# A change to a kernel

A Trainium2 kernel in raw Bass. Each change is traced through the code before it is run; then its result is given, and at the end why.

## The inputs

The reference program's inputs, by name, type and shape:

~~~text
x: float32 [32, 64, 128]
ctx_1024: float32 [32, 64, 128]
L0_xattn_Wq: float32 [128, 128]
L0_xattn_Wk: float32 [128, 128]
L0_xattn_Wv: float32 [128, 128]
L0_xattn_Wo: float32 [128, 128]
L0_ffn_gate_w: float32 [8, 128]
L0_ffn_experts_gate_up: float32 [8, 352, 128]
L0_ffn_experts_down: float32 [8, 128, 176]
L0_ffn_shared_gate_w: float32 [352, 128]
L0_ffn_shared_up_w: float32 [352, 128]
L0_ffn_shared_down_w: float32 [128, 352]
L0_ffn_shared_expert_gate_w: float32 [1, 128]
L1_xattn_Wq: float32 [128, 128]
L1_xattn_bq: float32 [128]
L1_xattn_Wk: float32 [128, 128]
L1_xattn_bk: float32 [128]
L1_xattn_Wv: float32 [128, 128]
L1_xattn_bv: float32 [128]
L1_ffn_w1: float32 [128, 512]
L1_ffn_b1: float32 [512]
L1_ffn_w2: float32 [512, 128]
L1_ffn_b2: float32 [128]
~~~

## The kernel

This version passes the check below. Parts that the changes do not touch are left out, as marked.

~~~python
from contextlib import ExitStack
import numpy as np
import concourse.bass as bass
from concourse import mybir
F32 = mybir.dt.float32
F32R = mybir.dt.float32r
I32 = mybir.dt.int32
ALU = mybir.AluOpType
ACT = mybir.ActivationFunctionType
AX_X = mybir.AxisListType.X
P = 128
BATCH, SEQ = 32, 64
NT = BATCH * SEQ // P
NPAIR = NT // 2
PW = 2 * P
HEADS, HD = 16, 8
NEXP, TOPK = 8, 2
INTER = 176
SHARED = 352
UNITS = NEXP + SHARED // INTER
UW = 2 * INTER
HC = -(-UNITS * INTER // P)
HPAD = HC * P
FF = 512
FC = FF // P
EPS = 1e-5
SCALE0 = HD ** -0.5
REPEAT0 = 3
QUANT = 256.0
KNOT = 64
W_Q0, W_K0, W_K1, W_Q1, W_V, W_UP = 0, 128, 256, 384, 512, 768
W_DOWN = W_UP + FF
W_GATE = W_DOWN + FF
W_EARLY = W_UP
NGATE = 10
W_COLS = W_GATE + NGATE
C_ID, C_WO, C_BV, C_MASK, C_TRI, C_ONES = 0, 128, 256, 384, 388, 452
C_BQ = C_ONES + 64
C_BK, C_B1 = C_BQ + 1, C_BQ + 2
C_COLS = C_B1 + FC + 1
ROUTE_STEPS = 14
def pair(g):
    return bass.ds(g * PW, PW)
def one(t):
    return bass.ds(t, 1)
def after(step, n):
    return not isinstance(step, int) or step >= n
def inside(step, n):
    return not isinstance(step, int) or 0 <= step < n
def steps(eng, first, lo, hi, stop, step):
    for k in range(first, lo):
        step(k, k % 2, k // 2)
    with eng.Fori(lo // 2, hi // 2) as r:
        for s in range(2):
            step(r * 2 + s, s, r)
    for k in range(hi, stop):
        step(k, k % 2, k // 2)
def bank_of(i, u):
    return (i * UNITS + u) % 4
def silu_of(i, v):
    return (i * (UNITS // 2) + v) % 2
class Steps:
    def __init__(self, eng, sem, base=0):
        self.eng, self.sem, self.n = eng, sem, base
    def did(self, ins):
        ins.then_inc(self.sem, 1)
        self.n = self.n + 1
    def wait(self):
        self.eng.wait_ge(self.sem, self.n)
def two_layers(nc, x_d, ctx_d, w_d, gu_d, down_d, const_d, out_d):
    with ExitStack() as ctx:
        def sb(name, shape, dt=F32):
            return ctx.enter_context(nc.sbuf_tensor(name, shape, dt))
        def sem(name):
            return ctx.enter_context(nc.semaphore(name))
# ... lines 76 to 94 left out
        AR = 2 * HC * PW
        arena_r = sb("arena_r", [P, AR], F32R)
        AF = 20864
        arena_f = sb("arena_f", [P, AF])
        def carve(arena, sizes):
            at, out = 0, []
            for n in sizes:
                out.append(arena[:, at:at + n])
                at += n
            assert at <= arena.shape[1]
            return out
# ... lines 106 to 115 left out
        ctxT = ctxT_.rearrange("p (s n) -> p s n", s=2)
        wraw = prob_[:, 0:W_COLS]
        ctx_hi_, ctx_lo_ = carve(arena_r, [4 * PW, 4 * PW])
        ctx_hi = ctx_hi_.rearrange("p (s b r n) -> p s b r n", s=2, b=4, r=2)
        ctx_lo = ctx_lo_.rearrange("p (s b r n) -> p s b r n", s=2, b=4, r=2)
        rowmax = sb("rowmax", [P, 2, 4, 4])
        hT_hi, hT_lo = (a.rearrange("p (c n) -> p c n", c=HC) for a in carve(arena_r, [HC * PW] * 2))
        hid_, act_, yT, lgT = carve(arena_f, [2 * HPAD, 2 * 2 * INTER, PW, PW])
        hid = hid_.rearrange("p (s n) -> p s n", s=2)
        silu = act_.rearrange("p (s u n) -> p s u n", s=2, u=2)
        gl = sb("gl", [P, 2, 16])
        gd = sb("gd", [P, 2, 12])
        ge = sb("ge", [P, 2, 12])
        gp = sb("gp", [P, 2, 8])
        beats = sb("beats", [P, 2, 8, 8])
        ties = sb("ties", [P, 2, 8, 8])
        rank = sb("rank", [P, 2, 8])
        wexp = sb("wexp", [P, 2, 2, UNITS])
        q1T_, k1s_, pd_, pblk_, pT_ = carve(arena_f[:, 5504:], [2 * PW, 2 * PW, 2 * P, 2 * PW, 2 * PW])
        q1T = q1T_.rearrange("p (s n) -> p s n", s=2)
# ... lines 136 to 157 left out
        ps = ctx.enter_context(nc.psum_tensor("ps", [P, 8, 512], F32))
        S = {}
# ... lines 160 to 172 left out
        """.split():
            S[name] = sem(name)
        def hold(eng, name, value):
            eng.wait_ge(S[name], value)
            eng.sem_inc(S["held"], 1)
        def split3(pe, out, w, m_hi, m_lo, n=P, first=True):
            pe.matmul(out, w_hi[:, w:w + n], m_hi, start=first, stop=False)
            pe.matmul(out, w_lo[:, w:w + n], m_hi, start=False, stop=False)
            return pe.matmul(out, w_hi[:, w:w + n], m_lo, start=False, stop=True)
# ... lines 182 to 201 left out
        def _(pe):
# ... lines 203 to 205 left out
            def project(g, s):
                pe.wait_ge(S["xn_ready"], g + 1)
                pe.wait_ge(S["xT_lo_ready"], g + 1)
                pe.wait_ge(S["xT_hi_ready"], g + 1)
                for i in range(2):
                    mm = pe.transpose(ps[:, 0, i * P:(i + 1) * P], xn[:, s, i, :], ident)
                mm.then_inc(S["xT_done"], 1)
                pe.wait_ge(S["ctx_hi_ready"], g + 1)
                pe.wait_ge(S["ctx_lo_ready"], g + 1)
                pe.wait_ge(S["k0_kept"], g + 1)
                split3(pe, ps[:, 2, 0:PW], W_K0, ctx_hi[:, s, :, 0], ctx_lo[:, s, :, 0]).then_inc(S["k0_done"], 1)
                pe.wait_ge(S["k1_kept"], g + 1)
                split3(pe, ps[:, 3, 0:PW], W_K1, ctx_hi[:, s, :, 0], ctx_lo[:, s, :, 0]).then_inc(S["k1_done"], 1)
                pe.wait_ge(S["v0_kept"], 2 * g + 2)
                pe.wait_ge(S["v1_kept"], 2 * g + 2)
                for i in range(2):
                    for b in range(2):
                        at = (s * 4 + 2 * i + b) * P
                        hi, lo = ctx_hi_[:, at:at + P], ctx_lo_[:, at:at + P]
                        o = ps[:, 4 + 2 * s + i, b * PW:(b + 1) * PW]
                        pe.matmul(o, hi, w_hi[:, W_V:W_V + PW], start=True, stop=False)
                        pe.matmul(o, hi, w_lo[:, W_V:W_V + PW], start=False, stop=False)
                        mm = pe.matmul(o, lo, w_hi[:, W_V:W_V + PW], start=False, stop=True)
                    mm.then_inc(S["v_done"], 1)
                pe.wait_ge(S["xT_lo_ready"], g + 2)
                pe.wait_ge(S["xT_hi_ready"], g + 2)
                pe.wait_ge(S["q_kept"], g + 1)
                split3(pe, ps[:, 1, 0:PW], W_Q0, xT_hi[:, s], xT_lo[:, s]).then_inc(S["q_done"], 1)
            with pe.Fori(0, NPAIR // 2) as r:
                for s in range(2):
                    project(r * 2 + s, s)
            def scores(t, s):
                pe.wait_ge(S["k_staged"], t + 1)
                pe.wait_ge(S["q_staged"], t + 1)
                if after(t, 1):
                    pe.wait_ge(S["diff_ready"], t)
                for h4 in range(4):
                    rows = slice(32 * h4, 32 * h4 + 32)
                    for b in range(2):
                        mm = pe.matmul(ps[b * SEQ:(b + 1) * SEQ, h4, 0:256],
                                       q_st[rows, s, b * SEQ:(b + 1) * SEQ],
                                       kexp_[rows, (2 * s + b) * 256:(2 * s + b + 1) * 256], start=True, stop=True)
                mm.then_inc(S["scores_done"], 1)
            def turn(t, s):
                pe.wait_ge(S["exp_done"], t + 1)
                for half in range(2):
                    if after(t, 1):
                        pe.wait_ge(S["probT_kept"], 2 * t - 1 + half)
                    for c in range(4):
                        cc = 4 * half + c
                        mm = pe.transpose(ps[:, 4 + half, c * P:(c + 1) * P],
                                          prob[:, s, cc * P:(cc + 1) * P], ident)
                    mm.then_inc(S["probT_done"], 1)
            def values(t, s):
                pe.wait_ge(S["probT_kept"], 2 * t + 2)
                pe.wait_ge(S["vblk_staged"], 2 * t + 2)
                if after(t, 1):
                    pe.wait_ge(S["oT_ready"], t)
                for b in range(2):
                    q = slice(b * SEQ, (b + 1) * SEQ)
                    for kind in range(2):
                        for par in range(2):
                            for j in range(4):
                                w = vblk[:, s, b, 2 * j + par] if kind == 0 else ones32[:, par]
                                at = kind * P + b * SEQ
                                mm = pe.matmul(ps[32 * j:32 * j + 32, 6, at:at + SEQ], w,
                                               probT[:, s, 2 * j + par, q], start=(par == 0), stop=(par == 1))
                mm.then_inc(S["pv_done"], 1)
            def out_proj(t, s):
                pe.wait_ge(S["oT_ready"], t + 1)
                if after(t, 1):
                    pe.wait_ge(S["x1_ready"], t)
                pe.matmul(ps[:, 7, 0:P], oT[:, s], woT, start=True, stop=True).then_inc(S["wo_done"], 1)
            def attend(t, s, _):
                if inside(t, NT):
                    scores(t, s)
                if not after(t, 1):
                    pe.wait_ge(S["v0_kept"], NT + 4)
                    pe.wait_ge(S["v1_kept"], NT + 4)
                if inside(t - 1, NT):
                    turn(t - 1, 1 - s)
                if inside(t - 2, NT):
                    values(t - 2, s)
                if inside(t - 3, NT):
                    out_proj(t - 3, 1 - s)
            for name, n in (("xT_hi_ready", NPAIR + 1), ("xT_lo_ready", NPAIR + 1), ("k0_kept", NPAIR + 1),
                            ("k1_kept", NPAIR + 1), ("q_kept", NPAIR + 1)):
                pe.wait_ge(S[name], n)
            steps(pe, 0, 4, NT, NT, attend)
            def route_turn(g, s, bank=7):
                pe.wait_ge(S["gxn_ready"], g + 1)
                if after(g, 1):
                    pe.wait_ge(S["gl_diff"], 2 * g)
                for i in range(2):
                    mm = pe.transpose(ps[:, bank, i * P:(i + 1) * P], xn[:, s, i, :], ident)
                mm.then_inc(S["gxT_done"], 1)
            def route_logits(g, s, bank=7):
                pe.wait_ge(S["gxT_hi"], g + 1)
                pe.wait_ge(S["gxT_lo"], g + 1)
                split3(pe, ps[0:NGATE, bank, PW:2 * PW], W_GATE, xT_hi[:, s], xT_lo[:, s], NGATE).then_inc(S["glT_done"], 1)
            def route_back(g, bank=7):
                hold(pe, "glT_kept", g + 1)
                for i in range(2):
                    mm = pe.transpose(ps[:, bank, i * 16:i * 16 + NGATE], lgT[0:NGATE, i * P:(i + 1) * P],
                                      const[0:NGATE, C_ID:C_ID + NGATE])
                mm.then_inc(S["gl_done"], 1)
            def unit(t, s, i, u):
                n = t * UNITS + u
                if after(t, 1) or u >= 4:
                    pe.wait_ge(S["hid_ready"], n - 3)
                for k, (a, b) in enumerate(((xT_hi, gu_hi), (xT_hi, gu_lo), (xT_lo, gu_hi))):
                    mm = pe.matmul(ps[:, bank_of(i, u), 0:UW], a[:, s, i * P:(i + 1) * P], b[:, u * UW:(u + 1) * UW],
                                   start=(k == 0), stop=(k == 2))
                mm.then_inc(S["unit_done"], 1)
            def hid_turn(t, i, q):
                if q == 0:
                    pe.wait_ge(S["hid_ready"], (t + 1) * UNITS)
                m = t * 4 + q
                if after(t, 1) or q >= 2:
                    pe.wait_ge(S["hT_lo_ready"], m - 1)
                for c in range(4 * q, min(4 * q + 4, HC)):
                    mm = pe.transpose(ps[:, 4 + q % 2, (c % 4) * P:(c % 4 + 1) * P], hid[:, i, c * P:(c + 1) * P], ident)
                mm.then_inc(S["hT_done"], 1)
# ... lines 329 to 338 left out
            def down_back(g):
                pe.wait_ge(S["yT_kept"], g + 1)
                for i in range(2):
                    mm = pe.transpose(ps[:, 6, PW + i * P:PW + (i + 1) * P], yT[:, i * P:(i + 1) * P], ident)
                mm.then_inc(S["y_done"], 1)
            def moe(g, s, _):
                last = not inside(g + 1, NPAIR)
                for u in range(UNITS):
                    unit(g * 2, s, 0, u)
                    if u % 2 == 1 and u < 9 and after(g, 1):
                        hid_turn(g * 2 - 1, 1, u // 2)
                    if u == 0 and not last:
                        route_turn(g + 1, 1 - s)
                    if u == 5 and not last:
                        route_logits(g + 1, 1 - s)
                if not last:
                    route_back(g + 1)
                if after(g, 1):
                    down(g - 1)
                for u in range(UNITS):
                    unit(g * 2 + 1, s, 1, u)
                    if u % 2 == 1 and u < 9:
                        hid_turn(g * 2, 0, u // 2)
                    if u == 2 and after(g, 1):
                        down_back(g - 1)
            pe.wait_ge(S["w_hi_ready"], 2)
            pe.wait_ge(S["w_lo_ready"], 2)
            pe.wait_ge(S["diff_ready"], NT)
            route_turn(0, 0, 3)
            attend(NT, 0, NT // 2)
# ... lines 369 to 376 left out
            def hid_turns(q):
                hid_turn(NT - 1, 1, q)
                hid_turn(NT - 1, 1, q + 1)
            def q1_turn(g, s):
                pe.wait_ge(S["axn_ready"], g + 1)
                if after(g, 2):
                    pe.wait_ge(S["axT_lo"], g - 1)
                for i in range(2):
                    mm = pe.transpose(ps[:, s, i * P:(i + 1) * P], xn[:, s, i, :], ident)
                mm.then_inc(S["axT_done"], 1)
            def q1_proj(g, s):
                pe.wait_ge(S["axT_hi"], g + 1)
                pe.wait_ge(S["axT_lo"], g + 1)
                if after(g, 1):
                    pe.wait_ge(S["aq_kept"], g)
                split3(pe, ps[:, 7, 0:PW], W_Q1, xT_hi[:, s], xT_lo[:, s]).then_inc(S["aq_done"], 1)
# ... lines 393 to 403 left out
            def p1_turn(g, s):
                pe.wait_ge(S["aexp_done"], g + 1)
                if after(g, 1):
                    pe.wait_ge(S["apT_kept"], g)
                for i in range(2):
                    mm = pe.transpose(ps[:, 4, i * P:(i + 1) * P], pblk[:, s, i], ident)
                mm.then_inc(S["apT_done"], 1)
            def values1(g, s):
                pe.wait_ge(S["apT_kept"], g + 1)
                if after(g, 2):
                    pe.wait_ge(S["x3_ready"], 2 * (g - 1))
                for i in range(2):
                    mm = pe.matmul(ps[:, 5 + s, i * P:(i + 1) * P], p1T[:, s, i], v1[:, g * 2 + i], start=True, stop=True)
                mm.then_inc(S["ao_done"], 1)
# ... lines 418 to 434 left out
            down_back(NPAIR - 1)
            pe.wait_ge(S["x2_ready"], NT)
            steps(pe, 0, 2, NPAIR - 2, NPAIR - 1, attend1)
            def ff_up(g, s):
# ... lines 439 to 464 left out
            def ff_back(g, s):
                pe.wait_ge(S["oq_ready"], g + 1)
                for i in range(2):
                    mm = pe.transpose(ps[:, 5 + s, PW + i * P:PW + (i + 1) * P], oq[:, s, i * P:(i + 1) * P], ident)
                mm.then_inc(S["fo_done"], 1)
            def feed(g, s, _):
                if inside(g + 2, NPAIR):
                    ff_up(g + 2, s)
                if inside(g - 2, NPAIR):
                    ff_back(g - 2, s)
                if inside(g - 1, NPAIR):
                    ff_down(g - 1, 1 - s)
# ... lines 477 to 486 left out
        def _(act):
# ... lines 488 to 490 left out
            act.sem_inc(S["v0_kept"], 4)
# ... lines 492 to 495 left out
            def context_high(g, s, half):
                act.wait_ge(S[f"ctx_in{s}"], 16 * (half + 1))
                if after(g, 2):
                    act.wait_ge(S["v_done"], 2 * (g - 1))
                src = ctxT[:, s].rearrange("p (b n) -> p b n", b=4).unsqueeze(2).broadcast_to([P, 4, 2, SEQ])
                act.copy(ctx_hi[:, s], src).then_inc(S["ctx_hi_ready"], 1)
            def keep_projections(g, s, half):
# ... lines 503 to 511 left out
                for i in range(2):
                    act.wait_ge(S["v_done"], 2 * g + i + 1)
                    src = ps[:, 4 + 2 * s + i, :].rearrange("p (b n) -> p b n", b=2)[:, :, 0:P]
                    act.copy(v0dup[:, bass.ds(g * 4 + 2 * i, 2), :], src).then_inc(S["v0_kept"], 1)
                act.wait_ge(S["q_done"], g + 1)
                act.copy(q0T[:, pair(g)], ps[:, 1, 0:PW]).then_inc(S["q_kept"], 1)
# ... lines 518 to 522 left out
            steps(act, 1, 2, NPAIR - 2, NPAIR, keep_projections)
            def keep_turned(t, s):
                for half in range(2):
                    act.wait_ge(S["probT_done"], 2 * t + half + 1)
                    if half == 0 and after(t, 2):
                        act.wait_ge(S["pv_done"], t - 1)
                    act.copy(probT[:, s, 4 * half:4 * half + 4].rearrange("p c n -> p (c n)"),
                             ps[:, 4 + half, :]).then_inc(S["probT_kept"], 1)
            def exps(t, s):
                act.wait_ge(S["diff_ready"], t + 1)
                act.activation(prob[:, s], prob[:, s], ACT.Exp, scale=SCALE0).then_inc(S["exp_done"], 1)
            def split_high(t):
                n, m = UNITS * UW // NT, HC * P // NT
                act.copy(gu_hi[:, bass.ds(t * n, n)], gu_raw[:, bass.ds(t * n, n)])
                act.copy(down_hi[:, bass.ds(t * m, m)], down_raw[:, bass.ds(t * m, m)]).then_inc(S["w_high"], 1)
            def stage_q(t, s):
                if after(t, 2):
                    act.wait_ge(S["scores_done"], t - 1)
                act.copy(q_st[:, s], q0T[:, bass.ds(t * P, P)]).then_inc(S["q_staged"], 1)
            act.wait_ge(S["q_kept"], NPAIR + 1)
            stage_q(0, 0)
            stage_q(1, 1)
            act.wait_ge(S["gu_in"], 16)
            act.wait_ge(S["down_in"], 16)
            def attend(t, s, _):
                if inside(t - 1, NT):
                    keep_turned(t - 1, 1 - s)
                if inside(t, NT):
                    exps(t, s)
                if inside(t + 2, NT):
                    stage_q(t + 2, s)
                if inside(t, NT):
                    split_high(t)
            steps(act, 0, 4, NT - 2, NT, attend)
            def route_high(g, s, bank=7):
                act.wait_ge(S["gxT_done"], g + 1)
                act.copy(xT_hi[:, s], ps[:, bank, 0:PW]).then_inc(S["gxT_hi"], 1)
            def route_keep(g, bank=7):
                act.wait_ge(S["glT_done"], g + 1)
                act.copy(lgT[0:NGATE, :], ps[0:NGATE, bank, PW:2 * PW]).then_inc(S["glT_kept"], 1)
            def route_exp(g):
                act.wait_ge(S["gl_diff"], 2 * g + 2)
                act.activation(ge[:, :, 0:10], gd[:, :, 0:10], ACT.Exp).then_inc(S["gexp_done"], 1)
            def silus(t, i, v):
                act.wait_ge(S["unit_done"], t * UNITS + 2 * v + 2)
                m = t * (UNITS // 2) + v
                if after(t, 1) or v >= 2:
                    act.wait_ge(S["hid_ready"], 2 * m - 2)
                b = bank_of(i, 2 * v)
                act.activation(silu[:, silu_of(i, v)], ps[:, b:b + 2, 0:INTER], ACT.Silu).then_inc(S["silu_done"], 1)
            def keep_high(t, i, q):
                act.wait_ge(S["hT_done"], t * 4 + q + 1)
                n = min(4, HC - 4 * q)
                act.copy(hT_hi[:, 4 * q:4 * q + n, i * P:(i + 1) * P],
                         ps[:, 4 + q % 2, 0:n * P].rearrange("p (c n) -> p c n", c=n)).then_inc(S["hT_hi_ready"], 1)
            def keep_y(g):
                act.wait_ge(S["down_done"], g + 1)
                act.copy(yT, ps[:, 6, 0:PW]).then_inc(S["yT_kept"], 1)
            def moe(g, s, _):
                last = not inside(g + 1, NPAIR)
                for v in range(UNITS // 2):
                    silus(g * 2, 0, v)
                    if v < 4 and after(g, 1):
                        keep_high(g * 2 - 1, 1, v)
                    if v == 0 and not last:
                        route_high(g + 1, 1 - s)
                    if v == 4 and not last:
                        route_keep(g + 1)
                if not last:
                    route_exp(g + 1)
                if after(g, 1):
                    keep_y(g - 1)
                for v in range(UNITS // 2):
                    silus(g * 2 + 1, 1, v)
                    if v < 4:
                        if v == 0 and after(g, 1):
                            act.wait_ge(S["down_done"], g)
                        keep_high(g * 2, 0, v)
            route_high(0, 0, 3)
            attend(NT, 0, NT // 2)
            act.wait_ge(S["vblk_staged"], 2 * NT)
            route_keep(0, 3)
            route_exp(0)
            steps(act, 0, 2, NPAIR - 2, NPAIR, moe)
            def q1_high(g, s):
                act.wait_ge(S["axT_done"], g + 1)
                act.copy(xT_hi[:, s], ps[:, s, 0:PW]).then_inc(S["axT_hi"], 1)
            def q1_keep(g, s):
                act.wait_ge(S["aq_done"], g + 1)
                act.activation(q1T[:, s], ps[:, 7, 0:PW], ACT.Identity,
                               bias=const[:, C_BQ:C_BQ + 1]).then_inc(S["aq_kept"], 1)
            def exps1(g, s):
                act.wait_ge(S["adiff"], g + 1)
                act.wait_ge(S["pblk_zero"], 1)
                for b in range(2):
                    rows = slice(b * SEQ, (b + 1) * SEQ)
                    e = act.activation(pblk[rows, s, :, b * SEQ:(b + 1) * SEQ], pdiff[rows, s], ACT.Exp)
                e.then_inc(S["aexp_done"], 1)
            def keep_p1T(g, s):
                act.wait_ge(S["apT_done"], g + 1)
                act.copy(p1T[:, s].rearrange("p t k -> p (t k)"), ps[:, 4, 0:PW]).then_inc(S["apT_kept"], 1)
            def attend1(g, s, _):
                if inside(g + 2, NPAIR):
                    q1_high(g + 2, s)
                if inside(g, NPAIR):
                    keep_p1T(g, s)
                if inside(g + 1, NPAIR):
                    exps1(g + 1, 1 - s)
                if inside(g + 2, NPAIR):
                    q1_keep(g + 2, s)
# ... lines 633 to 642 left out
            def ff_high(g, s):
                act.wait_ge(S["fxT_done"], g + 1)
                act.copy(xT_hi[:, s], ps[:, 7, 0:PW]).then_inc(S["fxT_hi"], 1)
            def ff_n(g, s):
                for c in range(FC):
                    if c % 2 == 0:
                        act.wait_ge(S["up_done"], g * 4 + c + 2)
                    if c == 0 and after(g, 2):
                        act.wait_ge(S["frac_ready"], g - 1)
                    act.activation(n_i[:, s, c * PW:(c + 1) * PW], ps[:, 2 * s + c // 2, (c % 2) * PW:(c % 2 + 1) * PW],
                                   ACT.Identity, bias=b_q[:, c:c + 1], scale=QUANT).then_inc(S["n_ready"], 1)
            def ff_gelu(g, s):
                act.wait_ge(S["base_ready"], g + 1)
                if after(g, 2):
                    act.wait_ge(S["y_ready"], g - 1)
                act.activation(g_lo[:, s], base_i[:, s], ACT.Gelu, scale=1 / QUANT).then_inc(S["glo_done"], 1)
                act.activation(g_hi[:, s], base_i[:, s], ACT.Gelu, scale=1 / QUANT,
                               bias=quarter[:]).then_inc(S["ghi_done"], 1)
            def ff_yhigh(g, s):
                act.wait_ge(S["y_ready"], g + 1)
                if after(g, 2):
                    act.wait_ge(S["fd_done"], g - 1)
                act.copy(yq_hi[:, s].rearrange("p c n -> p (c n)"), y_i[:, s]).then_inc(S["yq_hi_ready"], 1)
            def ff_out(g, s):
                act.wait_ge(S["fd_done"], g + 1)
                act.wait_ge(S["fo_done"], g + 1)
                act.activation(oq_i[:, s], ps[:, 5 + s, 0:PW], ACT.Identity,
                               bias=b_q[:, FC:FC + 1]).then_inc(S["oq_int"], 1)
# ... lines 671 to 686 left out
        def _(dve):
            dve.sem_inc(S["xT_lo_ready"], 1)
            dve.sem_inc(S["v1_kept"], 4)
# ... lines 690 to 692 left out
            def split_weights_low(cols, n):
                dve.wait_ge(S["w_hi_ready"], n)
                dve.tensor_tensor(w_lo[:, cols], wraw[:, cols], w_hi[:, cols].bitcast(F32),
                                  ALU.subtract).then_inc(S["w_lo_ready"], 1)
            def stats(t, g, i, norm):
                dve.bn_stats(moments[:, i], x[:, t, :]).then_inc(S[f"moments{norm}"], 1)
                hold(dve, f"rstd{norm}", g + 1)
                hold(dve, f"moments{norm}", t + 1)
                dve.bn_aggr(meanvar[:, i], moments[:, i]).then_inc(S[f"stats{norm}"], 1)
            def pair_stats(g, norm):
                for i in range(2):
                    dve.bn_stats(moments[:, i], x[:, g * 2 + i, :]).then_inc(S[f"moments{norm}"], 1)
                hold(dve, f"rstd{norm}", g + 1)
                hold(dve, f"moments{norm}", 2 * g + 2)
                for i in range(2):
                    dve.bn_aggr(meanvar[:, i], moments[:, i]).then_inc(S[f"stats{norm}"], 1)
            def normalise(g, s, ready, rstd_name):
                dve.wait_ge(S[rstd_name], g + 2)
                for i in range(2):
                    t = g * 2 + i
                    n = dve.tensor_scalar(xn[:, s, i], x[:, t, :], mean[:, one(t)], rstd[:, one(t)],
                                          ALU.subtract, ALU.mult)
                n.then_inc(S[ready], 1)
            def low_part(out, src, high, done):
                return dve.tensor_tensor(out, src, high.bitcast(F32), ALU.subtract).then_inc(S[done], 1)
            def keep_projections(g, s, _):
                if inside(g, NPAIR):
# ... lines 720 to 731 left out
            def keep_values(g, s):
                for i in range(2):
                    dve.wait_ge(S["v0_kept"], 2 * g + i + 5)
                    for b in range(2):
                        rows = slice(b * SEQ, (b + 1) * SEQ)
                        o = dve.tensor_tensor(v1[rows, g * 2 + i, :],
                                              ps[rows, 4 + 2 * s + i, b * PW + P:(b + 1) * PW],
                                              bv_rows[rows], ALU.add)
                    o.then_inc(S["v1_kept"], 1)
            dve.wait_ge(S["x_in"], 16)
            keep_projections(-2, 0, -1)
            split_weights_low(slice(0, W_EARLY), 1)
            dve.wait_ge(S["const_in"], 16)
            dve.tensor_scalar(b_q[:], const[:, C_B1:C_B1 + FC + 1], QUANT, None, ALU.mult).then_inc(S["b_scaled"], 1)
            keep_projections(-1, 1, -1)
            dve.wait_ge(S["x_rest_in"], 16)
            keep_projections(0, 0, 0)
            split_weights_low(slice(W_EARLY, W_COLS), 2)
            steps(dve, 1, 2, NPAIR - 2, NPAIR, keep_projections)
            def diffs(t, s):
                dve.wait_ge(S["scores_done"], t + 1)
                sc = ps[:, 0:4, 0:256].rearrange("p a (j k) -> p a j k", k=SEQ)
                dve.tensor_reduce(rowmax[:, s], sc, AX_X, ALU.max).then_inc(S["rowmax_ready"], 1)
                dve.wait_ge(S["rowmax_ready"], t + 1)
                if after(t, 2):
                    dve.wait_ge(S["probT_done"], 2 * t - 2)
                m = rowmax[:, s].unsqueeze(3).broadcast_to([P, 4, 4, SEQ])
                d = prob[:, s].rearrange("p (a j k) -> p a j k", a=4, j=4)
                dve.tensor_tensor(d, sc, m, ALU.subtract).then_inc(S["diff_ready"], 1)
            def heads_out(t, s):
                dve.wait_ge(S["pv_done"], t + 1)
                dve.reciprocal(rden, ps[:, 6, P:2 * P]).then_inc(S["rden_ready"], 1)
                dve.wait_ge(S["rden_ready"], t + 1)
                if after(t, 2):
                    dve.wait_ge(S["wo_done"], t - 1)
                dve.scalar_tensor_tensor(out=oT[:, s], in0=ps[:, 6, 0:P], scalar=float(REPEAT0),
                                         in1=rden, op0=ALU.mult, op1=ALU.mult).then_inc(S["oT_ready"], 1)
            def add_x(t, g, i):
                dve.wait_ge(S["wo_done"], t + 1)
                dve.tensor_tensor(x[:, t, :], ps[:, 7, 0:P], x[:, t, :], ALU.add).then_inc(S["x1_ready"], 1)
                hold(dve, "x1_ready", t + 1)
                stats(t, g, i, 1)
            def attend(t, s, half):
                if inside(t, NT):
                    diffs(t, s)
                if inside(t - 2, NT):
                    heads_out(t - 2, s)
                if inside(t - 3, NT):
                    add_x(t - 3, half - 2 + s, 1 - s)
            steps(dve, 0, 4, NT, NT, attend)
            own = Steps(dve, S["route_steps"])
            def route_norm(g, s):
                normalise(g, s, "gxn_ready", "rstd1")
            def route_low(g, s, bank=7):
                dve.wait_ge(S["gxT_hi"], g + 1)
                low_part(xT_lo[:, s], ps[:, bank, 0:PW], xT_hi[:, s], "gxT_lo")
            def route_diff(g, bank=7):
                own.n = g * ROUTE_STEPS
                dve.wait_ge(S["gl_done"], g + 1)
                lg = ps[:, bank, 0:32].rearrange("p (t n) -> p t n", t=2)
                own.did(dve.tensor_reduce(gl[:, :, 0], lg[:, :, 0:NEXP], AX_X, ALU.max))
                dve.tensor_scalar(gd[:, :, 8:10], lg[:, :, 8:10], -1.0, None, ALU.mult).then_inc(S["gl_diff"], 1)
                own.wait()
                dve.tensor_tensor(gd[:, :, 0:NEXP], lg[:, :, 0:NEXP],
                                  gl[:, :, 0:1].broadcast_to([P, 2, NEXP]), ALU.subtract).then_inc(S["gl_diff"], 1)
            def route_weights(g, s):
                own.n = g * ROUTE_STEPS + 1
                dve.wait_ge(S["gexp_done"], g + 1)
                own.did(dve.tensor_reduce(gl[:, :, 1], ge[:, :, 0:NEXP], AX_X, ALU.add))
                own.did(dve.tensor_scalar(gl[:, :, 2:3], ge[:, :, 8:9], 1.0, None, ALU.add))
                own.wait()
                own.did(dve.reciprocal(gl[:, :, 4:6], gl[:, :, 1:3]))
                own.wait()
                own.did(dve.tensor_tensor(gp[:], ge[:, :, 0:NEXP], gl[:, :, 4:5].broadcast_to([P, 2, NEXP]), ALU.mult))
                own.wait()
                for i in range(2):
                    mine = gp[:, i].unsqueeze(2).broadcast_to([P, NEXP, NEXP])
                    other = gp[:, i].unsqueeze(1).broadcast_to([P, NEXP, NEXP])
                    own.did(dve.tensor_tensor(beats[:, i], other, mine, ALU.is_gt))
                    own.did(dve.tensor_tensor(ties[:, i], other, mine, ALU.is_equal))
                own.wait()
                own.did(dve.tensor_tensor(ties[:], ties[:], tri.unsqueeze(1).broadcast_to([P, 2, 8, 8]), ALU.mult))
                own.wait()
                own.did(dve.tensor_tensor(beats[:], beats[:], ties[:], ALU.add))
                own.wait()
                own.did(dve.tensor_reduce(rank[:], beats[:], AX_X, ALU.add))
                own.wait()
                own.did(dve.scalar_tensor_tensor(out=wexp[:, s, :, 0:NEXP], in0=rank[:], scalar=float(TOPK) - 0.5,
                                                 in1=gp[:], op0=ALU.is_lt, op1=ALU.mult))
                own.did(dve.tensor_copy(wexp[:, s, :, NEXP:UNITS], gl[:, :, 5:6].broadcast_to([P, 2, 2])))
                own.wait()
            def products(t, s, i, u):
                if u % 2 == 0:
                    dve.wait_ge(S["silu_done"], t * (UNITS // 2) + u // 2 + 1)
                if u == 0 and after(t, 2):
                    dve.wait_ge(S["hT_done"], (t - 1) * 4)
                dve.scalar_tensor_tensor(out=hid[:, i, u * INTER:(u + 1) * INTER], in0=silu[:, silu_of(i, u // 2), u % 2],
                                         scalar=wexp[:, s, i, u:u + 1], in1=ps[:, bank_of(i, u), INTER:UW],
                                         op0=ALU.mult, op1=ALU.mult).then_inc(S["hid_ready"], 1)
            def keep_low(t, i, q):
                dve.wait_ge(S["hT_hi_ready"], t * 4 + q + 1)
                n = min(4, HC - 4 * q)
                dve.tensor_tensor(hT_lo[:, 4 * q:4 * q + n, i * P:(i + 1) * P],
                                  ps[:, 4 + q % 2, 0:n * P].rearrange("p (c n) -> p c n", c=n),
                                  hT_hi[:, 4 * q:4 * q + n, i * P:(i + 1) * P].bitcast(F32),
                                  ALU.subtract).then_inc(S["hT_lo_ready"], 1)
            def add_y(g):
                dve.wait_ge(S["y_done"], g + 1)
                for i in range(2):
                    t = g * 2 + i
                    dve.tensor_tensor(x[:, t, :], ps[:, 6, PW + i * P:PW + (i + 1) * P], x[:, t, :],
                                      ALU.add).then_inc(S["x2_ready"], 1)
            def moe(g, s, _):
                for u in range(UNITS):
                    products(g * 2, s, 0, u)
                    if u % 2 == 1 and u < 9 and after(g, 1):
                        keep_low(g * 2 - 1, 1, u // 2)
                    if u == 2 and inside(g + 1, NPAIR):
                        route_low(g + 1, 1 - s)
                if inside(g + 1, NPAIR):
                    route_diff(g + 1)
                    if inside(g + 2, NPAIR):
                        route_norm(g + 2, s)
                    route_weights(g + 1, 1 - s)
                for u in range(UNITS):
                    products(g * 2 + 1, s, 1, u)
                    if u % 2 == 1 and u < 9:
                        keep_low(g * 2, 0, u // 2)
                    if u == 4 and after(g, 1):
                        add_y(g - 1)
                    if u == 8 and after(g, 1):
                        hold(dve, "x2_ready", 2 * g)
                        pair_stats(g - 1, 2)
            dve.wait_ge(S["k_staged"], NT)
            dve.wait_ge(S["q_staged"], NT)
            dve.wait_ge(S["vblk_staged"], 2 * NT)
            dve.memset(hid[:, :, UNITS * INTER:HPAD], 0.0).then_inc(S["hid_zero"], 1)
            dve.wait_ge(S["hid_zero"], 1)
            route_norm(0, 0)
            attend(NT, 0, NT // 2)
            route_low(0, 0, 3)
            attend(NT + 1, 1, NT // 2)
            route_diff(0, 3)
            route_norm(1, 1)
            attend(NT + 2, 0, NT // 2 + 1)
            route_weights(0, 0)
            steps(dve, 0, 2, NPAIR - 2, NPAIR, moe)
            def q1_norm(g, s):
                if after(g, 2):
                    dve.wait_ge(S["axT_done"], g - 1)
                normalise(g, s, "axn_ready", "rstd2")
            def q1_low(g, s):
                dve.wait_ge(S["axT_hi"], g + 1)
                if after(g, 2):
                    dve.wait_ge(S["aq_done"], g - 1)
                low_part(xT_lo[:, s], ps[:, s, 0:PW], xT_hi[:, s], "axT_lo")
            def diffs1(g, s):
                dve.wait_ge(S["as_done"], g + 1)
                sc = ps[:, 2 + s, 0:2 * SEQ].rearrange("p (t k) -> p t k", t=2)
                dve.tensor_reduce(stat1[:, s, 0, :], sc, AX_X, ALU.max).then_inc(S["amax"], 1)
                dve.wait_ge(S["amax"], g + 1)
                dve.tensor_tensor(pdiff[:, s], sc, stat1[:, s, 0, :].unsqueeze(2).broadcast_to([P, 2, SEQ]),
                                  ALU.subtract).then_inc(S["adiff"], 1)
            def sums1(g, s):
                dve.wait_ge(S["aexp_done"], g + 1)
                dve.tensor_reduce(stat1[:, s, 1, :], pblk[:, s], AX_X, ALU.add).then_inc(S["astat"], 1)
                dve.wait_ge(S["astat"], 2 * g + 1)
                dve.reciprocal(stat1[:, s, 2, :], stat1[:, s, 1, :]).then_inc(S["astat"], 1)
                dve.wait_ge(S["astat"], 2 * g + 2)
            def add_v(g, s):
                dve.wait_ge(S["ao_done"], g + 1)
                for i in range(2):
                    t = g * 2 + i
                    dve.scalar_tensor_tensor(out=x[:, t, :], in0=ps[:, 5 + s, i * P:(i + 1) * P],
                                             scalar=stat1[:, s, 2, i:i + 1], in1=x[:, t, :],
                                             op0=ALU.mult, op1=ALU.add).then_inc(S["x3_ready"], 1)
                hold(dve, "x3_ready", 2 * g + 2)
                pair_stats(g, 3)
            dve.memset(pblk_, 0.0).then_inc(S["pblk_zero"], 1)
            def attend1(g, s, _):
                if inside(g + 2, NPAIR):
                    q1_norm(g + 2, s)
                if inside(g + 1, NPAIR):
                    diffs1(g + 1, 1 - s)
                if inside(g + 2, NPAIR):
                    q1_low(g + 2, s)
                if inside(g, NPAIR):
                    sums1(g, s)
                if inside(g - 1, NPAIR):
                    add_v(g - 1, 1 - s)
            q1_norm(0, 0)
            keep_low(NT - 1, 1, 0)
            keep_low(NT - 1, 1, 1)
            q1_low(0, 0)
            keep_low(NT - 1, 1, 2)
            keep_low(NT - 1, 1, 3)
            attend1(-1, 1, -1)
            add_y(NPAIR - 1)
            hold(dve, "x2_ready", NT)
            pair_stats(NPAIR - 1, 2)
            steps(dve, 0, 2, NPAIR - 2, NPAIR, attend1)
            def ff_norm(g, s):
                if after(g, 2):
                    dve.wait_ge(S["fxT_done"], g - 1)
                normalise(g, s, "fxn_ready", "rstd3")
            def ff_low(g, s):
                dve.wait_ge(S["fxT_hi"], g + 1)
                low_part(xT_lo[:, s], ps[:, 7, 0:PW], xT_hi[:, s], "fxT_lo")
            def ff_knots(g, s):
                dve.wait_ge(S["n_ready"], 4 * g + 4)
                if after(g, 2):
                    dve.wait_ge(S["ghi_done"], g - 1)
                dve.tensor_scalar(base_i[:, s], n_i[:, s], -KNOT, None, ALU.bitwise_and).then_inc(S["base_ready"], 1)
                dve.tensor_scalar(frac_i[:, s], n_i[:, s], KNOT - 1, None, ALU.bitwise_and).then_inc(S["frac_ready"], 1)
# ... lines 946 to 954 left out
            def ff_ylow(g, s):
                dve.wait_ge(S["yq_hi_ready"], g + 1)
                dve.tensor_tensor(yq_lo[:, s].rearrange("p c n -> p (c n)"), y_i[:, s],
                                  yq_hi[:, s].rearrange("p c n -> p (c n)").bitcast(F32),
                                  ALU.subtract).then_inc(S["yq_lo_ready"], 1)
            def ff_scale(g, s):
                dve.wait_ge(S["oq_int"], g + 3)
                dve.tensor_scalar(oq[:, s], oq_i[:, s], 1 / QUANT, None, ALU.mult).then_inc(S["oq_ready"], 1)
            def ff_add(g, s):
                dve.wait_ge(S["fo_done"], g + 3)
                for i in range(2):
                    t = g * 2 + i
                    dve.tensor_tensor(x[:, t, :], ps[:, 5 + s, PW + i * P:PW + (i + 1) * P], x[:, t, :],
                                      ALU.add).then_inc(S["x4_ready"], 1)
# ... lines 969 to 988 left out
        def _(pool):
            pool.wait_ge(S["consts_set"], 1)
            pool.sem_inc(S["rstd0"], 1)
            def free_meanvar(norm):
                pool.wait_ge(S[f"rstd{norm - 1}"], NPAIR + 1)
                pool.sem_inc(S[f"rstd{norm}"], 1)
            def rstds(g, norm):
                hold(pool, f"stats{norm}", 2 * g + 2)
                cols = bass.ds(g * 2, 2)
                pool.tensor_copy(mean[:, cols], meanvar[:, :, 0]).then_inc(S[f"veps{norm}"], 1)
                pool.tensor_scalar(veps[:], meanvar[:, :, 1], EPS, 1.0, ALU.add, ALU.mult).then_inc(S[f"veps{norm}"], 1)
                hold(pool, f"veps{norm}", 2 * g + 2)
                pool.tensor_tensor(rstd[:, cols], veps[:], minus_half[:], ALU.pow).then_inc(S[f"rstd{norm}"], 1)
            def context_low(g, s):
                hold(pool, "ctx_hi_ready", g + 1)
                src = ctxT[:, s].rearrange("p (b n) -> p b n", b=4).unsqueeze(2).broadcast_to([P, 4, 2, SEQ])
                pool.tensor_tensor(ctx_lo[:, s], src, ctx_hi[:, s].bitcast(F32), ALU.subtract).then_inc(S["ctx_lo_ready"], 1)
            rstds(0, 0)
            rstds(1, 0)
            context_low(0, 0)
            def project(g, s, _):
                if inside(g + 1, NPAIR):
                    context_low(g + 1, 1 - s)
                if inside(g + 2, NPAIR):
                    rstds(g + 2, 0)
            steps(pool, 0, 2, NPAIR - 2, NPAIR, project)
            pool.memset(vblk_, 0.0).then_inc(S["vblk_zero"], 1)
            pool.wait_ge(S["vblk_zero"], 1)
            def stage_k(t, s, half):
                hold(pool, "k0_kept", half + 2)
                if after(t, 2):
                    hold(pool, "scores_done", t - 1)
                src = k0T[:, bass.ds(t * P, P)].rearrange("p (b k) -> p b k", b=2)
                msk = const[:, C_MASK:C_MASK + 4]
                pool.tensor_tensor(kexp[:, s], src.unsqueeze(2).broadcast_to([P, 2, 4, SEQ]),
                                   msk.unsqueeze(1).unsqueeze(3).broadcast_to([P, 2, 4, SEQ]),
                                   ALU.mult).then_inc(S["k_staged"], 1)
# ... lines 1026 to 1036 left out
            def split_low(t):
                n, m = UNITS * UW // NT, HC * P // NT
                hold(pool, "w_high", t + 1)
                pool.tensor_tensor(gu_lo[:, bass.ds(t * n, n)], gu_raw[:, bass.ds(t * n, n)],
                                   gu_hi[:, bass.ds(t * n, n)].bitcast(F32), ALU.subtract).then_inc(S["w_low"], 1)
                pool.tensor_tensor(down_lo[:, bass.ds(t * m, m)], down_raw[:, bass.ds(t * m, m)],
                                   down_hi[:, bass.ds(t * m, m)].bitcast(F32), ALU.subtract).then_inc(S["w_low"], 1)
            def attend(t, s, half):
                if inside(t, NT):
                    stage_k(t, s, half)
                if inside(t - 1, NT):
                    stage_v(t - 1, 1 - s)
                if inside(t - 2, NT):
                    split_low(t - 2)
                if s == 1 and inside(half - 2, NPAIR):
                    rstds(half - 2, 1)
            free_meanvar(1)
            steps(pool, 0, 4, NT, NT + 4, attend)
            def stage_k1(g, s):
                if after(g, 2):
                    hold(pool, "as_done", g - 1)
                pool.tensor_copy(k1s[:, s], k1T[:, pair(g)]).then_inc(S["ak_staged"], 1)
            def attend1(g, s, _):
                if inside(g, NPAIR):
                    stage_k1(g, s)
                if inside(g - 3, NPAIR):
                    rstds(g - 3, 3)
# ... lines 1064 to 1070 left out
            def ff_slope(g, s):
                pool.wait_ge(S["glo_done"], g + 1)
                pool.wait_ge(S["ghi_done"], g + 1)
                pool.tensor_tensor(g_hi[:, s], g_hi[:, s], g_lo[:, s], ALU.subtract).then_inc(S["slope_ready"], 1)
            steps(pool, 0, 2, NPAIR, NPAIR, lambda g, s, _: ff_slope(g, s))
def kernel(**inputs):
# ... lines 1077 to 1079 left out
    def tokens_on_partitions(v):
        return v.reshape(NT, P, P).transpose(1, 0, 2)
    def chunks(v):
        return v.reshape(-1, P, v.shape[1]).transpose(1, 0, 2).reshape(P, -1)
# ... lines 1084 to 1105 left out
    args = [nc.dram_tensor(k, v.shape, F32, kind="ExternalInput").ap() for k, v in arrays.items()]
    out = nc.dram_tensor("out_0", (P, NT, P), F32, kind="ExternalOutput").ap()
# ... lines 1108 to 1111 left out
~~~

## The check

Each version is built for the chip and then run in the instruction-level simulator with its race detector on. The run must end, and the outputs must be finite and agree with the reference within bounds. A version can fail by a data race, a semaphore race, a deadlock, NaN or inf, wrong values, a read of memory that it has not written, or a refusal by the build. The simulator fills memory that was never written with NaN and refuses most reads of bytes that still belong to an earlier tile.

## Change 1, to the kernel above

~~~diff
--- before.py
+++ after.py
@@ -57,8 +57,8 @@
         step(k, k % 2, k // 2)
 def bank_of(i, u):
     return (i * UNITS + u) % 4
-def silu_of(i, v):
-    return (i * (UNITS // 2) + v) % 2
+def scores_bank(t):
+    return 4 if isinstance(t, int) and t == 1 else 0
 class Steps:
     def __init__(self, eng, sem, base=0):
         self.eng, self.sem, self.n = eng, sem, base
@@ -122,7 +122,7 @@
         hT_hi, hT_lo = (a.rearrange("p (c n) -> p c n", c=HC) for a in carve(arena_r, [HC * PW] * 2))
         hid_, act_, yT, lgT = carve(arena_f, [2 * HPAD, 2 * 2 * INTER, PW, PW])
         hid = hid_.rearrange("p (s n) -> p s n", s=2)
-        silu = act_.rearrange("p (s u n) -> p s u n", s=2, u=2)
+        silu = act_.rearrange("p (s n) -> p s n", s=4)
         gl = sb("gl", [P, 2, 16])
         gd = sb("gd", [P, 2, 12])
         ge = sb("ge", [P, 2, 12])
@@ -237,12 +237,14 @@
             def scores(t, s):
                 pe.wait_ge(S["k_staged"], t + 1)
                 pe.wait_ge(S["q_staged"], t + 1)
-                if after(t, 1):
+                if after(t, 3):
                     pe.wait_ge(S["diff_ready"], t)
+                elif after(t, 2):
+                    pe.wait_ge(S["diff_ready"], 1)
                 for h4 in range(4):
                     rows = slice(32 * h4, 32 * h4 + 32)
                     for b in range(2):
-                        mm = pe.matmul(ps[b * SEQ:(b + 1) * SEQ, h4, 0:256],
+                        mm = pe.matmul(ps[b * SEQ:(b + 1) * SEQ, scores_bank(t) + h4, 0:256],
                                        q_st[rows, s, b * SEQ:(b + 1) * SEQ],
                                        kexp_[rows, (2 * s + b) * 256:(2 * s + b + 1) * 256], start=True, stop=True)
                 mm.then_inc(S["scores_done"], 1)
@@ -279,9 +281,6 @@
             def attend(t, s, _):
                 if inside(t, NT):
                     scores(t, s)
-                if not after(t, 1):
-                    pe.wait_ge(S["v0_kept"], NT + 4)
-                    pe.wait_ge(S["v1_kept"], NT + 4)
                 if inside(t - 1, NT):
                     turn(t - 1, 1 - s)
                 if inside(t - 2, NT):
@@ -291,7 +290,16 @@
             for name, n in (("xT_hi_ready", NPAIR + 1), ("xT_lo_ready", NPAIR + 1), ("k0_kept", NPAIR + 1),
                             ("k1_kept", NPAIR + 1), ("q_kept", NPAIR + 1)):
                 pe.wait_ge(S[name], n)
-            steps(pe, 0, 4, NT, NT, attend)
+            scores(0, 0)
+            for name in ("v0_kept", "v1_kept"):
+                pe.wait_ge(S[name], NT + 4)
+            scores(1, 1)
+            scores(2, 0)
+            pe.wait_ge(S["diff_ready"], 2)
+            turn(0, 0)
+            turn(1, 1)
+            values(0, 0)
+            steps(pe, 3, 4, NT, NT, attend)
             def route_turn(g, s, bank=7):
                 pe.wait_ge(S["gxn_ready"], g + 1)
                 if after(g, 1):
@@ -545,12 +553,14 @@
             act.wait_ge(S["gu_in"], 16)
             act.wait_ge(S["down_in"], 16)
             def attend(t, s, _):
-                if inside(t - 1, NT):
+                if not after(t, 3) and after(t, 2):
+                    keep_turned(0, 0)
+                if inside(t - 1, NT) and after(t, 2):
                     keep_turned(t - 1, 1 - s)
+                if inside(t + 2, NT):
+                    stage_q(t + 2, s)
                 if inside(t, NT):
                     exps(t, s)
-                if inside(t + 2, NT):
-                    stage_q(t + 2, s)
                 if inside(t, NT):
                     split_high(t)
             steps(act, 0, 4, NT - 2, NT, attend)
@@ -563,13 +573,14 @@
             def route_exp(g):
                 act.wait_ge(S["gl_diff"], 2 * g + 2)
                 act.activation(ge[:, :, 0:10], gd[:, :, 0:10], ACT.Exp).then_inc(S["gexp_done"], 1)
-            def silus(t, i, v):
-                act.wait_ge(S["unit_done"], t * UNITS + 2 * v + 2)
-                m = t * (UNITS // 2) + v
-                if after(t, 1) or v >= 2:
-                    act.wait_ge(S["hid_ready"], 2 * m - 2)
-                b = bank_of(i, 2 * v)
-                act.activation(silu[:, silu_of(i, v)], ps[:, b:b + 2, 0:INTER], ACT.Silu).then_inc(S["silu_done"], 1)
+                act.activation(gl[:, :, 6], gd[:, :, 0], ACT.Silu)
+            def silus(t, i, u):
+                n = t * UNITS + u
+                act.wait_ge(S["unit_done"], n + 1)
+                if after(t, 1) or u >= 4:
+                    act.wait_ge(S["hid_ready"], n - 3)
+                b = bank_of(i, u)
+                act.activation(silu[:, b], ps[:, b, 0:INTER], ACT.Silu).then_inc(S["silu_done"], 1)
             def keep_high(t, i, q):
                 act.wait_ge(S["hT_done"], t * 4 + q + 1)
                 n = min(4, HC - 4 * q)
@@ -580,24 +591,24 @@
                 act.copy(yT, ps[:, 6, 0:PW]).then_inc(S["yT_kept"], 1)
             def moe(g, s, _):
                 last = not inside(g + 1, NPAIR)
-                for v in range(UNITS // 2):
-                    silus(g * 2, 0, v)
-                    if v < 4 and after(g, 1):
-                        keep_high(g * 2 - 1, 1, v)
-                    if v == 0 and not last:
+                for u in range(UNITS):
+                    silus(g * 2, 0, u)
+                    if u % 2 == 1 and u < 9 and after(g, 1):
+                        keep_high(g * 2 - 1, 1, u // 2)
+                    if u == 2 and not last:
                         route_high(g + 1, 1 - s)
-                    if v == 4 and not last:
+                    if u == 8 and not last:
                         route_keep(g + 1)
                 if not last:
                     route_exp(g + 1)
                 if after(g, 1):
                     keep_y(g - 1)
-                for v in range(UNITS // 2):
-                    silus(g * 2 + 1, 1, v)
-                    if v < 4:
-                        if v == 0 and after(g, 1):
+                for u in range(UNITS):
+                    silus(g * 2 + 1, 1, u)
+                    if u % 2 == 1 and u < 9:
+                        if u == 1 and after(g, 1):
                             act.wait_ge(S["down_done"], g)
-                        keep_high(g * 2, 0, v)
+                        keep_high(g * 2, 0, u // 2)
             route_high(0, 0, 3)
             attend(NT, 0, NT // 2)
             act.wait_ge(S["vblk_staged"], 2 * NT)
@@ -750,7 +761,8 @@
             steps(dve, 1, 2, NPAIR - 2, NPAIR, keep_projections)
             def diffs(t, s):
                 dve.wait_ge(S["scores_done"], t + 1)
-                sc = ps[:, 0:4, 0:256].rearrange("p a (j k) -> p a j k", k=SEQ)
+                b = scores_bank(t)
+                sc = ps[:, b:b + 4, 0:256].rearrange("p a (j k) -> p a j k", k=SEQ)
                 dve.tensor_reduce(rowmax[:, s], sc, AX_X, ALU.max).then_inc(S["rowmax_ready"], 1)
                 dve.wait_ge(S["rowmax_ready"], t + 1)
                 if after(t, 2):
@@ -821,11 +833,10 @@
                 own.did(dve.tensor_copy(wexp[:, s, :, NEXP:UNITS], gl[:, :, 5:6].broadcast_to([P, 2, 2])))
                 own.wait()
             def products(t, s, i, u):
-                if u % 2 == 0:
-                    dve.wait_ge(S["silu_done"], t * (UNITS // 2) + u // 2 + 1)
+                dve.wait_ge(S["silu_done"], t * UNITS + u + 1)
                 if u == 0 and after(t, 2):
                     dve.wait_ge(S["hT_done"], (t - 1) * 4)
-                dve.scalar_tensor_tensor(out=hid[:, i, u * INTER:(u + 1) * INTER], in0=silu[:, silu_of(i, u // 2), u % 2],
+                dve.scalar_tensor_tensor(out=hid[:, i, u * INTER:(u + 1) * INTER], in0=silu[:, bank_of(i, u)],
                                          scalar=wexp[:, s, i, u:u + 1], in1=ps[:, bank_of(i, u), INTER:UW],
                                          op0=ALU.mult, op1=ALU.mult).then_inc(S["hid_ready"], 1)
             def keep_low(t, i, q):
@@ -853,15 +864,15 @@
                     if inside(g + 2, NPAIR):
                         route_norm(g + 2, s)
                     route_weights(g + 1, 1 - s)
+                if after(g, 2):
+                    hold(dve, "x2_ready", 2 * (g - 1))
+                    pair_stats(g - 2, 2)
                 for u in range(UNITS):
                     products(g * 2 + 1, s, 1, u)
                     if u % 2 == 1 and u < 9:
                         keep_low(g * 2, 0, u // 2)
-                    if u == 4 and after(g, 1):
+                    if u == 6 and after(g, 1):
                         add_y(g - 1)
-                    if u == 8 and after(g, 1):
-                        hold(dve, "x2_ready", 2 * g)
-                        pair_stats(g - 1, 2)
             dve.wait_ge(S["k_staged"], NT)
             dve.wait_ge(S["q_staged"], NT)
             dve.wait_ge(S["vblk_staged"], 2 * NT)
@@ -920,6 +931,7 @@
                 if inside(g - 1, NPAIR):
                     add_v(g - 1, 1 - s)
             q1_norm(0, 0)
+            pair_stats(NPAIR - 2, 2)
             keep_low(NT - 1, 1, 0)
             keep_low(NT - 1, 1, 1)
             q1_low(0, 0)
@@ -1004,8 +1016,8 @@
                 src = ctxT[:, s].rearrange("p (b n) -> p b n", b=4).unsqueeze(2).broadcast_to([P, 4, 2, SEQ])
                 pool.tensor_tensor(ctx_lo[:, s], src, ctx_hi[:, s].bitcast(F32), ALU.subtract).then_inc(S["ctx_lo_ready"], 1)
             rstds(0, 0)
+            context_low(0, 0)
             rstds(1, 0)
-            context_low(0, 0)
             def project(g, s, _):
                 if inside(g + 1, NPAIR):
                     context_low(g + 1, 1 - s)
~~~

### Trace

1. Hunks in order (NT = 16, NPAIR = 8, UNITS = 10, INTER = 176):
- `silu_of` goes; `scores_bank(1)` = 4, else 0.
- `silu` becomes 4 slots of 176 in the same `act_` (704 columns).
- PE `scores`: new `diff_ready` waits; tile 1 writes banks 4-7.
- PE `attend` loses the `v0_kept`/`v1_kept` waits; they move into a hand-written prologue; the loop starts at 3.
- ACT `attend`: `keep_turned(0)` deferred to step 2; `stage_q` before `exps`.
- ACT `route_exp`: an added Silu reading `gd[:, :, 0]`, writing `gl[:, :, 6]`, no increment.
- ACT `silus`/`moe`: one unit per activation; `silu_done` counts units.
- DVE `diffs` reads `scores_bank(t)`; `products` waits per unit.
- DVE `moe`: `pair_stats(g - 2, 2)` mid-step; `add_y` at u == 6; an extra `pair_stats(6, 2)` in the tail.
- Pool: `context_low(0, 0)` before `rstds(1, 0)`.

2. Banks in the prologue. `scores(1)` writes 4-7, last read by the value keepers; the waits at `NT + 4` = 20 (4 preset plus 16) stand just before it. `scores(2)` writes 0-3 after `diff_ready >= 1`, the end of `diffs(0)`. `turn(0)` writes banks 4, 5 after `diff_ready >= 2`, the end of `diffs(1)`; that PE wait also covers `values(0)` (bank 6) and `out_proj(0)` (bank 7). `scores(3)` waits for 3. The old loop to t = 2 issued the same set: scores 0-2, turn 0-1, values 0. In the `Fori`, t is symbolic, so bank 0 and the plain wait apply.

3. Can the prologue cycle? ACT order: stage_q(2), exps(0), stage_q(3), exps(1), keep_turned(0), keep_turned(1), stage_q(4), exps(2). stage_q(2) needs `scores_done >= 1`; stage_q(3) needs 2, and `scores(1)` needs only `q_staged >= 2`, `k_staged >= 2` and the value keeps. `scores(2)` needs `k_staged >= 3`: Pool order is stage_k(0), stage_k(1), stage_v(0), stage_k(2); `stage_v` is left out, and it was already ahead of `turn(1)` on the PE path but not of `turn(0)`, which this change alters. `diffs(2)` waits `probT_done >= 2` from `turn(0)`, which needs `exp_done >= 1` and `diff_ready >= 2`, both met. `turn(1)` needs `probT_kept >= 1, 2` from keep_turned(0), reached after exps(1). `values(0)` needs `vblk_staged >= 2`. On the printed lines every wait is met. `steps(act, 0, 4, ...)` runs t = 2 as an int, so `not after(2, 3) and after(2, 2)` fires once; for symbolic t it is false.

4. Per-unit silu. Slot b = (10i + u) % 4 equals n % 4 for n = 10t + u, since t = 2g + i and 20g is a multiple of 4. The previous reader is product n − 4, which brings `hid_ready` to n − 3: the wait matches (n = 4 waits 1; n = 159 waits 156). `products` waits `silu_done >= n + 1`, so DVE reads bank b only after ACT has left it. PE's `unit` waits the same n − 3 before rewriting the bank.

5. New order in `moe`: cycles? ACT `keep_high(.., q)` after silu 2q+1 needs `hT_done` from `hid_turn` issued after unit 2q+1, which waits `hT_lo_ready >= m - 1` from `keep_low` q − 2, earlier on DVE. `route_high` after silu 2 feeds DVE `route_low` after product 2; PE `route_logits` after unit 5 waits for it; unit 5 needs product 1 only. `route_keep` after silu 8: `glT_done` comes after unit 5. PE `route_back` follows unit 9. In the second half `down_done >= g` is waited after silu 1; `down(g - 1)` precedes those units on PE. `add_y` at u == 6 needs `y_done` from after unit 2, and the next `down` writes bank 6 after `route_back(g + 2)`, behind unit 9's wait on product 5 of the next tile, later on DVE than `add_y`. No cycle, and bank 6 is ordered.

6. The added Silu's read. It reads `gd[:, :, 0]` after `gl_diff >= 2g + 2`, so the data is written. Who next writes `gd[:, :, 0:NEXP]`? `route_diff(g + 1)` on DVE. Is it ordered after the Silu's completion? The Silu has no increment; `gexp_done` sits on the Exp before it and says nothing of it. Later ACT instructions do increment: `route_diff(g + 1)` waits `gl_done >= g + 2`, from `route_back`, which holds on `glT_kept >= g + 2`, from ACT's `route_keep(g + 1)`, issued long after the Silu. The Trainium skill, page "PSUM — Partial Sum Buffer", states that the ScalarE queue is strict FIFO; a later ACT increment therefore stands behind it, with many waited ACT instructions between. The read closes on that chain.

7. The added Silu's write. `gl` is `[P, 2, 16]`. DVE touches columns 0 (`route_diff`), 1, 2, 4:6 written and 0:1, 1:3, 4:5, 5:6 read. Column 6 is touched by nobody else, so `route_weights(g)` running alongside meets disjoint bytes. The write-after-write between successive Silus on column 6 is same-engine, one pair step apart, with the chain of step 6 between: Silu(g), `glT_kept`, `gl_done`, `gl_diff`, ACT's wait, Silu(g + 1). Input is logit minus max, finite; fp32 SBUF operands of shape [P, 2] are legal for ScalarE.

8. Moved `pair_stats` in the loop. Step g = 2..7 runs pairs 0..5 after `hold x2_ready >= 2(g - 1)`: g = 2 waits 2 (add_y(0) in step 1), g = 7 waits 12 (add_y(5) in step 6). The read-after-write on `x` is held. Pool's `rstds(.., 2)` schedule is left out.

9. The tail `pair_stats(6, 2)`. It reads `x[:, 12]`, `x[:, 13]`, written by `add_y(6)` in step 7 at u == 6, which raises `x2_ready` to 14. The old code had `hold(dve, "x2_ready", 2 * g)` = 14 before it. Now the last DVE wait on `x2_ready` is 12, executed before that `add_y`. Does another wait order it? Between them on DVE: products 7, 8, 9, `keep_low` q = 3 after product 7, and `q1_norm(0)`. That `keep_low(14, 0, 3)` waits `hT_hi_ready >= 60`, from ACT after `hT_done >= 60`, from PE `hid_turn(14, 0, 3)`, which waits `hT_lo_ready >= 58` (keep_low q = 1, before `add_y`). Product 9 waits silu 9, unit 9, `hid_ready` from product 5: before `add_y`. `q1_norm(0)` waits `rstd2 >= 2`, from pair 0's stats. No waited chain starts at or after `add_y(6)`.

10. The Trainium skill, page "VectorE: DVE Perf Modes", warns that consecutive DVE ops without a semaphore give stale same-engine reads, and that the compiler treats such a read as needing a semaphore; an intervening op removed the staleness on the chip, but that is no semaphore edge. The passing code holds after every such write (`x1_ready`, `x2_ready`, `x3_ready`), and here `bn_stats` on tiles 12 and 13 has none: `hold rstd2` and `hold moments2` come after the reads. The later `hold x2_ready NT` covers only pair 7.

11. Pool swap. `context_low(0)` needs `ctx_hi_ready >= 1` from ACT, which depends on a DMA only. `rstds(1, 0)` still follows; its consumers wait on `rstd0` counts that are unchanged.

12. Weighing. The prologue, silu slots and dummy Silu close on quoted waits; no deadlock shows on the printed lines. The one open place is the DVE write of `x[:, 12:14]` by `add_y(6)` followed by `bn_stats` with the `x2_ready` hold dropped, present on every schedule. The forecast is a data race on `x` at the tail `pair_stats`.

Verdict before the run: it fails with a data race (chance of passing: 22 in 100).

### Result

The version failed with a data race.

~~~text
RaceCondition: Single-core race (core 0)
READ(x) without proper synchronization with prior op WRITE(x) which is DVE instruction #611, but this READ is only synchronized with DVE instructions through #608.
Prior Instruction I-4883 : DVE TensorTensor wait:S[y_done]>=7 out=[dt.float32@x_set+1536:[[2048, 128], [1, 128]]] in=[dt.float32@ps_set+3328:[[4096, 128], [1, 128]], dt.float32@x_set+1536:[[2048, 128], [1, 128]]] op=AluOpType.add  update:S[x2_ready]++1
Current Instruction I-4897 : DVE BNStats out=[dt.float32@moments_set:[[12, 128], [1, 6]]] in=[dt.float32@x_set+1536:[[2048, 128], [1, 128]]]  update:S[moments2]++1
~~~

## Trying a fix

Step 9 found it: the write waiting `y_done` >= 7 is `add_y(6)`, and offset 1536 = 12 * 128 is `x[:, 12]`. `BNStats` in the tail's `pair_stats(NPAIR - 2, 2)` reads it, synchronized with DVE only through #608, short of write #611. The missing hold is `x2_ready` >= 14.

~~~diff
--- before.py
+++ after.py
@@ -932,4 +932,5 @@
                     add_v(g - 1, 1 - s)
             q1_norm(0, 0)
+            hold(dve, "x2_ready", NT - 2)
             pair_stats(NPAIR - 2, 2)
             keep_low(NT - 1, 1, 0)
~~~

Seven `add_y` calls bring `x2_ready` to 14 = `NT - 2`, so the hold covers tiles 12 and 13, and its increments all precede it on DVE: it cannot block. Pair 7 keeps its own hold at `NT`. Holds in this part again number seven, as before the change. The remaining risk is a later fault hidden by this stop, likely in left-out tail or Pool lines; the printed waits suggest none. Chance of passing: 88 in 100.

The patched version passed the check.

The run confirms that the missing hold was the fault and that no further one stops the check; on a chip the patched version was not run. The patch cures it with a wait on both writes of `add_y(6)`, and keeps the whole change. It gives up starting `bn_stats` before those adds complete. The seven holds counted above are those on `x2_ready` for pairs 0 to 6; `pair_stats` has holds of its own. Another place, not run: move the call under the printed `hold(dve, "x2_ready", NT)`. That hold covers the read, but the call would then stand behind `attend1(-1, 1, -1)`, and whether the waits in it can be met before Pool has pair 6's statistics rests on left-out PE and Pool lines.

## Why change 1 failed

The checker's rule decides: VectorE queue order alone does not order a read after an earlier VectorE write. Before the change `hold(dve, "x2_ready", 2 * g)` did. The Trainium skill, page "VectorE: DVE Perf Modes", reports stale reads without a semaphore, removed by one intervening instruction; several stand here, `products` 7 to 9 among them, so a stale read on a chip looks unlikely, though the page adds that AWS's compiler treats such a read as needing a semaphore; not run on a chip.

The trace in hindsight. Step 9 decided it; its counts 12, 14, 60 and 58 recompute. Its list of the instructions between omits `dve.memset(pblk_, 0.0)`, which has no wait and changes nothing. In step 3, `stage_v(0)` precedes `stage_k(2)`, which `scores(2)` waits for; `scores(2)` stood between `turn(0)` and `turn(1)` in the original and now stands before both. The doubt on the left-out `stage_v` is settled for the check by the patched version. Step 5 is loose: "the next `down` writes bank 6 after `route_back(g + 2)`" fails for `down(6)`, issued in the last step where no `route_back` runs (unit 9's wait still orders it), and for `down(7)`, whose call is left out. Step 6 took completion order from FIFO queueing; the patched version keeps that Silu and passes, which settles the checker only. Step 11's "depends on a DMA only" reads the waits inside `context_high` alone; the ACT lines in front of its first call are left out, and the pass of the patched version settles that for the check.

To carry over. When a read is moved, for example out of a loop into a hand-written tail, carry its wait along, or find another wait whose chain starts at or after the write: compare the last value waited on the writer's semaphore with the value that the last write of those bytes produces, also when writer and reader are both on VectorE.
